# A change to a kernel

A Trainium2 kernel in Tile. Each change is traced through the code before it is run; then its result is given, and at the end why.

## The inputs

The reference program's inputs, by name, type and shape:

~~~text
x: float32 [8, 112, 256]
ctx_512: float32 [8, 375, 128]
L0_attn_Wih_q: float32 [1024, 256]
L0_attn_Whh_q: float32 [1024, 256]
L0_attn_b_q: float32 [1024]
L0_attn_Wih_k: float32 [1024, 256]
L0_attn_Whh_k: float32 [1024, 256]
L0_attn_b_k: float32 [1024]
L0_attn_Wq1: float32 [64, 256]
L0_attn_bq1: float32 [64]
L0_attn_Wq2: float32 [1024, 64]
L0_attn_bq2: float32 [1024]
L0_attn_Wk1: float32 [64, 256]
L0_attn_bk1: float32 [64]
L0_attn_Wk2: float32 [256, 64]
L0_attn_bk2: float32 [256]
L0_attn_Wv: float32 [256, 256]
L0_attn_bv: float32 [256]
L0_attn_Wo: float32 [256, 1024]
L0_xattn_Wq: float32 [256, 256]
L0_xattn_bq: float32 [256]
L0_xattn_Wk: float32 [128, 256]
L0_xattn_bk: float32 [256]
L0_xattn_Wv: float32 [128, 256]
L0_xattn_bv: float32 [256]
L0_ffn_w_gate: int32 [768, 256]
L0_ffn_w_up: int32 [768, 256]
L0_ffn_w_down: int32 [256, 768]
L1_attn_Wq: float32 [256, 256]
L1_attn_bq: float32 [256]
L1_attn_Wk: float32 [256, 256]
L1_attn_bk: float32 [256]
L1_attn_Wv: float32 [256, 256]
L1_attn_bv: float32 [256]
L1_attn_Wo: float32 [256, 256]
L1_attn_bo: float32 [256]
L1_xattn_Wq: float32 [256, 256]
L1_xattn_bq: float32 [256]
L1_xattn_Wk: float32 [128, 256]
L1_xattn_bk: float32 [256]
L1_xattn_Wv: float32 [128, 256]
L1_xattn_bv: float32 [256]
L1_xattn_Wo: float32 [256, 256]
L1_xattn_bo: float32 [256]
L1_ffn_gate_w: float32 [9, 256]
L1_ffn_dyn_gate_w: float32 [8, 128, 256]
L1_ffn_dyn_up_w: float32 [8, 128, 256]
L1_ffn_dyn_down_w: float32 [8, 256, 128]
L1_ffn_sh_gate_w: float32 [1, 512, 256]
L1_ffn_sh_up_w: float32 [1, 512, 256]
L1_ffn_sh_down_w: float32 [1, 256, 512]
L2_attn_Wq: float32 [256, 1024]
L2_attn_Wk: float32 [256, 512]
L2_attn_Wv: float32 [256, 512]
L2_attn_Wo: float32 [1024, 256]
L2_xattn_ln1_g: float32 [256]
L2_xattn_ln1_b: float32 [256]
L2_xattn_ln2_g: float32 [256]
L2_xattn_ln2_b: float32 [256]
L2_xattn_a1_wq: float32 [16, 256, 32]
L2_xattn_a1_wk: float32 [16, 256, 32]
L2_xattn_a1_wv: float32 [16, 256, 32]
L2_xattn_a1_li1_w: float32 [512, 256]
L2_xattn_a1_li1_b: float32 [256]
L2_xattn_a1_lnx_g: float32 [256]
L2_xattn_a1_lnx_b: float32 [256]
L2_xattn_a1_lny_g: float32 [256]
L2_xattn_a1_lny_b: float32 [256]
L2_xattn_a1_ln3_g: float32 [256]
L2_xattn_a1_ln3_b: float32 [256]
L2_xattn_a1_li2_w: float32 [256, 1024]
L2_xattn_a1_li2_b: float32 [1024]
L2_xattn_a1_li3_w: float32 [1024, 256]
L2_xattn_a1_li3_b: float32 [256]
L2_xattn_a2_wq: float32 [16, 256, 32]
L2_xattn_a2_wk: float32 [16, 128, 32]
L2_xattn_a2_wv: float32 [16, 128, 32]
L2_xattn_a2_li1_w: float32 [512, 256]
L2_xattn_a2_li1_b: float32 [256]
L2_xattn_a2_lnx_g: float32 [256]
L2_xattn_a2_lnx_b: float32 [256]
L2_xattn_a2_lny_g: float32 [128]
L2_xattn_a2_lny_b: float32 [128]
L2_xattn_a2_ln3_g: float32 [256]
L2_xattn_a2_ln3_b: float32 [256]
L2_xattn_a2_li2_w: float32 [256, 1024]
L2_xattn_a2_li2_b: float32 [1024]
L2_xattn_a2_li3_w: float32 [1024, 256]
L2_xattn_a2_li3_b: float32 [256]
L2_ffn_w1_w: float32 [1024, 256]
L2_ffn_w1_s: float32 [1024]
L2_ffn_w2_w: float32 [1024, 256]
L2_ffn_w2_s: float32 [1024]
L2_ffn_h1_w: float32 [1024, 1024]
L2_ffn_h1_s: float32 [1024]
L2_ffn_h2_w: float32 [1024, 1024]
L2_ffn_h2_s: float32 [1024]
L2_ffn_w3_w: float32 [256, 1024]
L2_ffn_w3_s: float32 [256]
L3_attn_Wp: float32 [256, 40]
L3_attn_bp: float32 [40]
L3_attn_Wv: float32 [256, 256]
L3_attn_Wo: float32 [256, 256]
L3_xattn_Wq: float32 [256, 256]
L3_xattn_Wkv: float32 [512, 128]
L3_xattn_Wo: float32 [256, 256]
L3_ffn_gate_w: float32 [1024, 256]
L3_ffn_up_w: float32 [1024, 256]
L3_ffn_down_w: float32 [256, 1024]
L3_ffn_s_in: float32 [1]
L3_ffn_s_in_down: float32 [1]
~~~

## The kernel

This version passes the check below. Parts that the changes do not touch are left out, as marked.

~~~python
from contextlib import ExitStack
import numpy as np
import concourse.bass as bass
import concourse.tile as tile
from concourse import bass_isa, mybir
from concourse._compat import with_exitstack
F32 = mybir.dt.float32
I32 = mybir.dt.int32
BF16 = mybir.dt.bfloat16
AF = mybir.ActivationFunctionType
ALU = mybir.AluOpType
AX = mybir.AxisListType
ET = mybir.EngineType
PSUM = bass.MemoryType.PSUM
P = 128
S, NB, D = 112, 8, 256
T = S * NB
HT = T // 2
HB = NB // 2
CTX, CH, NCH, DC = 375, 125, 3, 128
# ... lines 21 to 25 left out
def _fm(w):
    k, n = w.shape
    return w.reshape(k // P, P, n).transpose(1, 0, 2).reshape(P, -1)
def _col(v):
    return v.reshape(-1, P).T
def _row(v):
    return np.broadcast_to(v[None, :], (P, v.shape[0]))
def _spread(w, hd=16, to=32):
    k = w.shape[0]
    out = np.zeros((k, 16, to), w.dtype)
    out[:, :, :hd] = w.reshape(k, 16, hd)
    return out.reshape(k, 16 * to)
_SLOTS = [8 * (n // 2) + 2 * j + n % 2 for n in range(4) for j in range(4)]
def _slots(w):
    return w.reshape(-1, 16, 16)[:, _SLOTS].reshape(w.shape)
def _halves(w):
    out = np.zeros((w.shape[0], 4, 4, 2, 16), w.dtype)
    a = w.reshape(-1, 16, 16)[:, _SLOTS].reshape(-1, 4, 4, 16)
    for n in range(4):
        out[:, n, :, n % 2] = a[:, n]
    return out.reshape(-1, 512)
# ... lines 47 to 53 stand in the diff
    return w.reshape(2, 2, 4, 64, *rest).swapaxes(1, 2).reshape(1024, *rest)
def _down(w):
    return w.transpose(0, 2, 1).reshape(-1, D)
def _weights(inp):
    def g(layer):
        return lambda name: inp[f"{layer}_{name}"]
    a, xa, f = g("L0_attn"), g("L0_xattn"), g("L0_ffn")
    blobs = [
        [("l0a_ih_q", _fm(_gates(a("Wih_q")).T))],
        [("l0a_hh_q", _fm(_gates(a("Whh_q")).T))],
        [("l0a_ih_k", _fm(_gates(a("Wih_k")).T))],
        [("l0a_hh_k", _fm(_gates(a("Whh_k")).T))],
        [("l0a_b_q", _row(_gates(a("b_q")))), ("l0a_b_k", _row(_gates(a("b_k"))))],
        [
            ("l0a_wq2", _pairs(a("Wq2")).T),
            ("l0a_wk2", a("Wk2").T),
            ("l0a_wq1", _fm(a("Wq1").T)),
            ("l0a_wk1", _fm(a("Wk1").T)),
            ("l0a_bv", _row(a("bv"))),
        ],
        [
# ... lines 75 to 92 left out
    gate = np.concatenate([f("dyn_gate_w").reshape(-1, D), f("sh_gate_w").reshape(-1, D)]).T
    up = np.concatenate([f("dyn_up_w").reshape(-1, D), f("sh_up_w").reshape(-1, D)]).T
    down = np.concatenate([_down(f("dyn_down_w")), _down(f("sh_down_w"))])
# ... lines 96 to 115 left out
    for j in range(3):
        cols = slice(512 * j, 512 * j + 512)
        blobs.append([(f"l1f_gate{j}", _fm(gate[:, cols])), (f"l1f_up{j}", _fm(up[:, cols]))])
    for j in range(2):
        blobs.append([(f"l1f_down{j}", _fm(down[768 * j : 768 * j + 768]))])
# ... lines 121 to 127 left out
    def heads(w):
        return w.transpose(1, 0, 2).reshape(w.shape[1], -1)
# ... lines 130 to 160 left out
    for n in ("h1", "h2"):
        for j in range(4):
            blobs.append([(f"l2f_{n}_{j}", _fm(f(f"{n}_w")[256 * j : 256 * j + 256].T))])
    blobs.append([("l2f_w3", _fm(f("w3_w").T))])
    v2 = [(f"l2f_{n}_s", _col(f(f"{n}_s"))) for n in ("w1", "w2", "h1", "h2")]
    for pf in ("a1", "a2"):
        for n in ("lnx_g", "lnx_b", "lny_g", "lny_b", "ln3_g", "ln3_b", "li2_b"):
            v2.append((f"{pf}_{n}", _col(xa(f"{pf}_{n}"))))
# ... lines 169 to 180 left out
            ("l3x_wv", _slots(wkv[:, D:])),
            ("l2f_w3_s", _row(inp["L2_ffn_w3_s"])),
        ],
        [("l3x_wo", _fm(_spread(_slots(xa("Wo"))).T))],
    ]
    raw = [_fm(f("gate_w")), _fm(f("up_w")), _fm(f("down_w"))]
    v3 = [
        ("l3f_s_in", np.broadcast_to(f("s_in")[None, :], (P, 1))),
        ("l3f_s_in_down", np.broadcast_to(f("s_in_down")[None, :], (P, 1))),
    ]
    return blobs, ints, raw, v0 + v1 + v2 + v3
def _constants():
    f32 = np.float32
    i = np.arange(S)
    le = (i[:, None] <= i[None, :]).astype(f32)
    d = i[:, None] - i[None, :]
    k = np.where(np.abs(d) <= 3, np.exp(-(d.astype(f32) ** 2) / f32(2.0 * 0.4**2)), 0).astype(f32)
    local = k / (k.sum(axis=-1, keepdims=True) + f32(1e-10))
    inv = (1.0 / 10000.0 ** (np.arange(0, 128, 2, dtype=f32) / f32(128))).astype(f32)
    ang = np.outer(inv, i.astype(f32)).astype(f32)
# ... lines 201 to 207 stand in the diff
        ("causal", np.where(le.T > 0, f32(0), f32(NEG))),
        ("le", le),
        ("gt", 1 - le),
        ("localT", f32(1.0 - 0.6) * local.T),
        ("cos", np.concatenate([cos, cos])),
        ("sin", np.concatenate([sin, -sin])),
        ("ones", np.ones((S, S), f32)),
        ("pick", pick.reshape(P, 512)),
        ("sums", sums),
        ("first", np.broadcast_to(np.arange(8, 0, -1, dtype=f32)[None], (P, 8))),
    ]
def _lay(parts, cols=None):
    at, where = 0, {}
    width = cols or sum(a.shape[1] for _, a in parts)
    out = np.zeros((P, width), np.float32)
    for name, a in parts:
        assert a.dtype == np.float32, name
        out[: a.shape[0], at : at + a.shape[1]] = a
        where[name] = (at, *a.shape)
        at += a.shape[1]
    assert at <= width
    return out, where, at
def _pack(inp):
    blobs, ints, raw, vec = _weights(inp)
    laid = [_lay(b, COLS) for b in blobs]
    where = {n: (i, *w) for i, (_, ws, _) in enumerate(laid) for n, w in ws.items()}
    v, vw, _ = _lay(vec)
    c, cw, _ = _lay(_constants())
    arrays = {
        "in_x": np.ascontiguousarray(inp["x"]),
        "in_ctx": np.ascontiguousarray(inp["ctx_512"].reshape(NB * CTX, DC)),
        "in_ctxT": np.ascontiguousarray(inp["ctx_512"].reshape(NB * CTX, DC).T),
        "in_w": np.stack([a for a, _, _ in laid]),
        "in_wint": np.stack(ints),
        "in_wq": np.stack(raw),
# ... lines 243 to 245 left out
    return arrays, (where, [n for _, _, n in laid], vw, cw)
class _Ring:
    def __init__(self, nc, pool, src, where, used):
        self.nc, self.pool, self.src, self.where, self.used = nc, pool, src, where, used
        self.tiles, self.dead = [], 0
        self.load()
    def load(self):
        while len(self.tiles) < min(len(self.used), self.dead + NBUF):
# ... lines 254 to 257 left out
            self.tiles.append(t)
# ... lines 259 to 261 left out
    def __call__(self, name, k=None):
        i, at, rows, cols = self.where[name]
        assert self.dead <= i < len(self.tiles), name
        ap = self.tiles[i][:rows, at : at + cols]
        return ap if k is None else ap.rearrange("p (k n) -> p k n", k=k)
class _Kernel:
    def __init__(self, ctx, tc, args, plan):
# ... lines 269 to 271 left out
        pool = ctx.enter_context(tc.tile_pool(name="keep", bufs=1))
        self.small = ctx.enter_context(tc.tile_pool(name="small", bufs=4))
        ring = ctx.enter_context(tc.tile_pool(name="ring", bufs=NBUF))
# ... lines 275 to 278 left out
        nv, ncst = args["in_vec"].shape[1], args["in_const"].shape[1]
# ... lines 280 to 289 left out
    def c(self, name):
        at, rows, cols = self.cw[name]
        return self.cst[:rows, at : at + cols]
    def v(self, name, i=0):
        at, rows, _ = self.vw[name]
        return self.vec[:rows, at + i : at + i + 1]
    def t(self, pool, shape, tag, dt=F32):
        self.n += 1
        return pool.tile(shape, dt, tag=tag, name=f"{tag}_{self.n}")
    def cp(self, out, in_):
# ... lines 300 to 302 left out
        else:
            self.nc.scalar.copy(out, in_)
    def mm(self, out, pairs):
        for i, (lhsT, rhs) in enumerate(pairs):
# ... lines 307 to 333 left out
    def normalise(self, src, dst, rows=S, n=NB, twice=False):
        mv, rs = self.stats(src, rows, n, twice)
        for i in range(n):
            self.nc.vector.tensor_scalar(
                dst[:rows, i, :], src[:rows, i, :], mv[:rows, i, 0:1], rs[:, i : i + 1],
                ALU.subtract, ALU.mult,
            )
    def transposed(self, src, ps, evac, halves=(0, 1), tag="tr"):
        for half in halves:
            for kc in range(2):
                evac(self.turned(src, ps, kc, half, tag), kc, half)
    def ln_T(self, ps, half=None, tag="tr"):
        for h in (0, 1) if half is None else (half,):
            bs = slice(h * HB, (h + 1) * HB)
            self.normalise(self.x[:, bs, :], self.xn[:, bs, :], n=HB)
            for kc in range(2):
                self.cp(self.xnT[:, kc, h * HT : (h + 1) * HT], self.turned(self.xn, ps, kc, h, tag))
    def turned(self, src, ps, kc, half, tag="tr"):
        tp = self.t(ps, [P, 512], tag)
        for j in range(HB):
            self.nc.tensor.transpose(
                tp[:, j * S : (j + 1) * S],
                src[:S, half * HB + j, kc * P : (kc + 1) * P],
# ... lines 357 to 359 left out
    def tokens(self, b, src=None):
        src = self.xnT if src is None else src
        return [src[:, k, b * S : (b + 1) * S] for k in range(src.shape[1])]
    def add_to_x(self, b, ps, row=None):
        nc = self.nc
        if row is not None:
            nc.gpsimd.tensor_tensor(self.x[:S, b, :], self.x[:S, b, :], row[:S, :], ALU.add)
        nc.vector.tensor_tensor(self.x[:S, b, :], ps, self.x[:S, b, :], ALU.add)
    def softmax_rows(self, sc, work, heads, scale, mask=None):
# ... lines 369 to 372 left out
        if mask is not None:
# ... lines 374 to 376 left out
        nc.vector.tensor_tensor(e, src, mx[:, :, None].to_broadcast([S, heads, S]), ALU.subtract)
        nc.scalar.activation(e, e, AF.Exp, scale=scale)
        return e
    def heads_T(self, e, work, ps, heads, mask=None):
# ... lines 381 to 386 left out
        if mask is None:
# ... lines 388 to 391 left out
    def scores(self, ps, qk):
        sc = self.t(ps, [P, 512], "sc")
        for j, (q, k) in enumerate(qk):
            self.mm(sc[:S, j * S : (j + 1) * S], [(q, k)])
        return sc[:S, : len(qk) * S].rearrange("p (h t) -> p h t", h=len(qk))
    def out_T(self, o, work, ps, cols):
        n = cols // P
        oT = self.t(work, [P, n, S], "oT")
        for c0 in range(0, n, 4):
            m = min(4, n - c0)
            tp = self.t(ps, [P, 512], "tr")
            for j in range(m):
                c = c0 + j
                self.nc.tensor.transpose(
                    tp[:, j * S : (j + 1) * S], o[:S, c * P : (c + 1) * P], self.ident[:S, :S]
                )
            self.cp(oT[:, c0 : c0 + m, :], tp[:, : m * S].rearrange("p (c s) -> p c s", c=m))
        return [oT[:, c, :] for c in range(n)]
    def project(self, ps, b, o_T, wo):
        out = self.t(ps, [P, 512], "mm")[:S, :D]
        self.mm(out, [(o, wo[:, c, :]) for c, o in enumerate(o_T)])
        return out
    def self_psum(self, ctx):
        return ctx.enter_context(self.tc.tile_pool(name="ps_self", bufs=2, space=PSUM))
    def l0_attn(self):
        nc, tc, w = self.nc, self.tc, self.w
        with ExitStack() as outer:
            keep = outer.enter_context(tc.tile_pool(name="l0a", bufs=1))
# ... lines 420 to 426 stand in the diff
                wv = w("l0a_wv", 2)
                nc.gpsimd.memset(vv[:S, :, :, 64:65], 1.0)
                bv = w("l0a_bv").rearrange("p (h d) -> p h d", h=4)
                for b in range(NB):
                    pm = self.t(ps, [P, 512], "mm")[:S, :D]
                    self.mm(pm, [(x, wv[:, k, :]) for k, x in enumerate(self.tokens(b))])
                    nc.vector.tensor_tensor(
                        vv[:S, b, :, :64], pm.rearrange("p (h d) -> p h d", h=4), bv[:S], ALU.add
                    )
            self.l0_attend(hs, vv)
        w.done("l0a_bv")
    def ln_T_mm(self, ps, xs):
        self.normalise(self.x, self.xn)
        for half in range(2):
            for kc in range(2):
                tp = self.t(ps, [P, 512], "mm")
                for j in range(HB):
                    self.nc.tensor.transpose(
                        tp[:, j * S : (j + 1) * S],
                        self.xn[:S, half * HB + j, kc * P : (kc + 1) * P],
                        self.ident[:S, :S],
# ... lines 448 to 529 stand in the diff
        with ExitStack() as ctx:
            acts = ctx.enter_context(tc.tile_pool(name="l0a_q", bufs=1))
            work = ctx.enter_context(tc.tile_pool(name="l0a_w", bufs=2))
            ps = self.self_psum(ctx)
            for half in range(2):
                bs = slice(half * HB, (half + 1) * HB)
                hid = []
                for l, name in ((0, "q"), (1, "k")):
                    pm = self.t(ps, [P, 512], "mm")[:64, :HT]
                    w1 = w(f"l0a_w{name}1", 2)
                    self.mm(
                        pm,
                        [(w1[:, k, :], hs[:, :, l, k, bs].rearrange("p t b -> p b t")) for k in range(2)],
                    )
                    h = self.t(acts, [64, HT], f"hid{name}")
                    nc.scalar.activation(h, pm, AF.Relu, bias=self.v(f"l0a_b{name}1"))
                    hid.append(h)
                qT = self.t(acts, [P, 8, HT], "qT")
                kT = self.t(acts, [P, 2, HT], "kT")
                for out, h, n, name, scale in ((qT, hid[0], 8, "q", 0.125), (kT, hid[1], 2, "k", 1.0)):
                    w2 = w(f"l0a_w{name}2")
# ... lines 551 to 556 left out
                for j in range(HB):
                    b = half * HB + j
                    cols = slice(j * S, (j + 1) * S)
                    o = self.t(work, [P, 16, 64], "o")
                    for g in range(4):
                        r = slice((g % 2) * 64, (g % 2) * 64 + 64)
# ... lines 563 to 571 left out
                    oT = self.out_T(o.rearrange("p h d -> p (h d)"), work, ps, 1024)
                    self.add_to_x(b, self.project(ps, b, oT, wo))
    def divided(self, out, av, hd, factor=None):
        nc = self.nc
        n = out.shape[1]
        ri = self.t(self.small, [P, 16], "ri")[:S, :n]
        nc.vector.reciprocal(ri, av[:, :, hd])
        if factor is not None:
# ... lines 580 to 583 left out
    def l0_xattn(self):
        nc, tc, w = self.nc, self.tc, self.w
        with ExitStack() as ctx:
            acts = ctx.enter_context(tc.tile_pool(name="l0x", bufs=1))
            work = ctx.enter_context(tc.tile_pool(name="l0x_w", bufs=2))
            ps = ctx.enter_context(tc.tile_pool(name="ps_l0x", bufs=2, space=PSUM))
# ... lines 590 to 593 left out
            for half in range(2):
                cols = slice(half * HT, (half + 1) * HT)
# ... lines 596 to 599 left out
            for b in range(NB):
                cT = self.ctxT[:, b * CTX : (b + 1) * CTX]
                kT = self.t(work, [P, 2, CTX], "kT")
                for c in range(2):
                    pm = self.t(ps, [P, 512], "mm")[:, :CTX]
                    self.mm(pm, [(wk[:, c * P : (c + 1) * P], cT)])
                    nc.scalar.activation(kT[:, c, :], pm, AF.Identity, bias=self.v("l0x_bk", c))
                vb = self.t(work, [P, NCH, D], "vb")
                for c in range(NCH):
                    pm = self.t(ps, [P, 512], "mm")[:CH, :D]
                    self.mm(pm, [(cT[:, c * CH : (c + 1) * CH], wv)])
                    nc.vector.tensor_tensor(vb[:CH, c, :], pm, bv[:CH, :], ALU.add)
                sc = self.t(ps, [P, 512], "sc")[:S, :CTX]
                self.mm(sc, [(q, kT[:, c, :]) for c, q in enumerate(self.tokens(b, qT))])
# ... lines 614 to 616 left out
                nc.scalar.activation(e, sc, AF.Exp, bias=nm)
# ... lines 618 to 637 left out
    def l0_ffn(self):
        nc, tc = self.nc, self.tc
        with ExitStack() as ctx:
            wp = ctx.enter_context(tc.tile_pool(name="l0f_w", bufs=1))
            acts = ctx.enter_context(tc.tile_pool(name="l0f", bufs=2))
            ps = ctx.enter_context(tc.tile_pool(name="ps_l0f", bufs=2, space=PSUM))
            ws = []
            for i in range(3):
# ... lines 646 to 649 left out
                ws.append(wf)
# ... lines 651 to 653 left out
            for half in range(2):
                hT = self.t(acts, [P, 6, HT], "hT")
                for c in range(6):
                    gu = self.gate_up(ps, wg, wu, slice(c * P, (c + 1) * P), half)
                    sg = self.t(acts, [P, HT], "sg")
                    nc.scalar.activation(sg, gu[:, 0, :HT], AF.Silu)
                    nc.vector.tensor_tensor(hT[:, c, :], gu[:, 1, :HT], sg, ALU.mult)
                self.ffn_out(ps, hT, [wd[:, c, :] for c in range(6)], half)
    def gate_up(self, ps, wg, wu, cols, half):
        gu = self.t(ps, [P, 2, 512], "gu")
        toks = slice(half * HT, (half + 1) * HT)
        for i, m in enumerate((wg, wu)):
            self.mm(gu[:, i, :HT], [(m[:, k, cols], self.xnT[:, k, toks]) for k in range(2)])
        return gu
    def ffn_out(self, ps, hT, wd, half):
        for j in range(HB):
            pm = self.t(ps, [P, 512], "mm")[:S, :D]
            self.mm(pm, [(hT[:, c, j * S : (j + 1) * S], m) for c, m in enumerate(wd)])
            self.add_to_x(half * HB + j, pm)
    def head_scores(self, ps, q, k, hd):
        sc = [self.t(ps, [P, 512], f"s{j}")[:S, : 4 * S].rearrange("p (c t) -> p c t", c=4) for j in range(4)]
        for c in range(4):
            for j in range(4):
                r = slice(32 * j, 32 * j + hd)
                self.mm(sc[j][:, c, :], [(q(r, c), k(r, c))])
        return sc
    def shifts(self, sc, nm, at):
        for j in range(4):
            self.nc.vector.tensor_reduce(nm[:S, :, j, at], sc[j], AX.X, ALU.max, negate=True)
# ... lines 683 to 689 left out
    def weighted(self, ps, eT, vb):
        av = self.t(ps, [P, 512], "av")[:, : 4 * S].rearrange("p (c s) -> p c s", c=4)
        for c in range(4):
            for j in range(4):
                self.nc.tensor.matmul(
                    av[32 * j : 32 * j + 32, c, :], vb[:S, 4 * c + j, :], eT[j][:, c, :],
                    start=True, stop=True, skip_group_check=True,
                )
        return av
    def l1_attn(self):
# ... lines 700 to 702 left out
        with ExitStack() as ctx:
            acts = ctx.enter_context(tc.tile_pool(name="l1a", bufs=1))
            work = ctx.enter_context(tc.tile_pool(name="l1a_w", bufs=2))
            ps1 = ctx.enter_context(tc.tile_pool(name="ps1_l1a", bufs=1, space=PSUM))
            ps = ctx.enter_context(tc.tile_pool(name="ps_l1a", bufs=2, space=PSUM))
# ... lines 708 to 715 left out
            def query_key(half, c, which):
                cols = slice(half * HT, (half + 1) * HT)
# ... lines 718 to 721 left out
            def value(b):
                pm = self.t(ps, [P, 512], "mm")[:S, :D]
                self.mm(pm, [(x, wv[:, k, :]) for k, x in enumerate(self.tokens(b))])
# ... lines 725 to 728 left out
            def score(b):
                cols = slice(b * S, (b + 1) * S)
# ... lines 731 to 736 left out
            def exponent(b):
                cols = slice(b * S, (b + 1) * S)
                qa = qas.pop(b)
                sT = self.head_scores(ps1, lambda r, c: kT[r, c, cols], lambda r, c: qa[r, c, :], 17)
                eTs[b] = []
                for j in range(4):
                    eT = self.t(work, [P, 4, S], f"eT{j}")[:S]
                    nc.scalar.activation(eT, sT[j], AF.Exp)
                    eTs[b].append(eT)
            def attend(b):
                av = self.weighted(ps1, eTs.pop(b), vbs[b % 2])
                oTs[b] = self.t(work, [P, 4, S], "oT")
                nc.scalar.copy(oTs[b], av)
# ... lines 750 to 763 left out
            def divide(b):
                tp = self.chunks_T(ps1, wides.pop(b))
                nc.vector.tensor_tensor(oTs[b], tp, oTs[b], ALU.mult)
                nc.vector.tensor_tensor(oTs[b], lvs.pop(b), oTs[b], ALU.add)
            def result(b):
                oT = oTs.pop(b)
                self.add_to_x(b, self.project(ps, b, [oT[:, c, :] for c in range(4)], wo), bo)
# ... lines 771 to 776 left out
            with tc.manual_schedule(engines={ET.PE, ET.DVE, ET.Activation}):
# ... lines 778 to 796 left out
    def cross(self, name, cT, qsrc, wq, wk, wv, wo, hd, scale, finish, ctx, bq=None, bk=None, bv=None):
        nc, tc = self.nc, self.tc
        acts = ctx.enter_context(tc.tile_pool(name=f"{name}_q", bufs=1))
        work = ctx.enter_context(tc.tile_pool(name=f"{name}_w", bufs=2))
        ps1 = ctx.enter_context(tc.tile_pool(name=f"ps1_{name}", bufs=1, space=PSUM))
        ps = ctx.enter_context(tc.tile_pool(name=f"ps_{name}", bufs=2, space=PSUM))
        ps4 = ctx.enter_context(tc.tile_pool(name=f"ps4_{name}", bufs=4, space=PSUM))
# ... lines 804 to 811 left out
        def key(b, c):
# ... lines 813 to 815 left out
            self.mm(pm, [(wk[:, c * P : (c + 1) * P], cT[:, b * CTX : (b + 1) * CTX])])
            if bk is None:
                nc.scalar.copy(keys[b][:, c, :], pm)
            else:
                nc.scalar.activation(keys[b][:, c, :], pm, AF.Identity, bias=self.v(bk, c))
        def value(b, i):
            pm = self.t(ps1, [P, 512], "mm")[:CH, : 16 * hd]
            at = b * CTX + i * CH
            self.mm(pm, [(cT[:, at : at + CH], wv)])
            src, dst = pm.rearrange("p (h d) -> p h d", h=16), values[b % 2][:CH, i, :, :hd]
            if bv is None:
# ... lines 827 to 830 left out
        def query(half, c):
            cols = slice(half * HT, (half + 1) * HT)
            pm = self.t(ps1, [P, 512], "mm")[:, :HT]
            self.mm(pm, [(wq[:, k, c * P : (c + 1) * P], self.xnT[:, k, cols]) for k in range(2)])
            if bq is None:
# ... lines 836 to 839 left out
        def score(b, c):
            toks = slice(b * S, (b + 1) * S)
            es[b, c] = [self.t(ps4, [P, 512], "sc")[:S, :CTX] for _ in range(4)]
            for j, sc in enumerate(es[b, c]):
                r = slice(32 * j, 32 * j + 32)
                self.mm(sc, [(qT[r, c, toks], keys[b][r, c * nk // 4, :])])
        def exponent(b, c):
            if c == 0 and not dense:
                sums[b] = self.t(self.small, [P, 16], "xsu")[:S]
            for j, sc in enumerate(es[b, c]):
# ... lines 850 to 852 left out
                at = 4 * c + j
                if dense:
                    nc.scalar.activation(e, sc, AF.Exp, bias=nm)
                else:
                    nc.scalar.activation(e, sc, AF.Exp, bias=nm, accum_out=sums[b][:, at : at + 1])
                es[b, c][j] = e
        def turn(b, c, j):
# ... lines 860 to 867 left out
            if j % 2:
                nc.scalar.copy(eT, src)
# ... lines 870 to 872 left out
        def attend(b, c):
            if c == 0:
                avs[b] = self.t(ps1, [P, 512], "av")
            for i in range(NCH):
                for j in range(4):
                    nc.tensor.matmul(
# ... lines 879 to 883 left out
                        skip_group_check=True,
                    )
            if c == 3:
                oTs[b] = self.t(work, [P, 4, S], "xoT")
                nc.scalar.copy(oTs[b], avs.pop(b)[:, : 4 * S].rearrange("p (c s) -> p c s", c=4))
# ... lines 889 to 898 left out
        def divide(b):
# ... lines 900 to 906 left out
            oT = oTs[b]
            nc.vector.tensor_tensor(oT, tp[:, : 4 * S].rearrange("p (c s) -> p c s", c=4), oT, ALU.mult)
# ... lines 909 to 918 left out
        steps = [(b, c) for b in range(NB) for c in range(4)]
        with tc.manual_schedule(engines={ET.PE, ET.DVE, ET.Activation}):
            score(0, 0)
            exponent(0, 0)
            for n, (b, c) in enumerate(steps):
# ... lines 924 to 931 left out
                if n + 1 < len(steps):
                    score(*steps[n + 1])
                turn(b, c, 3)
                if n + 1 < len(steps):
                    exponent(*steps[n + 1])
# ... lines 937 to 962 left out
    def l1_ffn(self):
        nc, tc, w = self.nc, self.tc, self.w
        with ExitStack() as ctx:
            acts = ctx.enter_context(tc.tile_pool(name="l1f", bufs=1))
            work = ctx.enter_context(tc.tile_pool(name="l1f_w", bufs=2))
            ps = ctx.enter_context(tc.tile_pool(name="ps_l1f", bufs=2, space=PSUM))
            self.ln_T(ps)
            route = self.route(ps, acts)
            gw = next(route)
# ... lines 972 to 974 left out
            hTs = [self.t(acts, [P, 12, HT], f"hT{half}") for half in range(2)]
# ... lines 976 to 978 left out
            def weights(half, gw):
                toks = slice(half * HT, (half + 1) * HT)
# ... lines 981 to 985 left out
                nc.scalar.copy(wT[:, toks], tp[:9, :HT])
                for c in range(9):
                    yield
# ... lines 989 to 992 left out
            steps = []
            with tc.manual_schedule(engines={ET.PE, ET.DVE, ET.Activation}):
                for half in range(2):
                    for c in range(12):
                        gu = self.gate_up(ps, gates[c // 4], ups[c // 4], slice((c % 4) * P, (c % 4 + 1) * P), half)
                        sg = self.t(work, [P, HT], "sg")
                        nc.scalar.activation(sg, gu[:, 0, :HT], AF.Silu)
                        if gw is None:
                            gw = next(route)
                        elif not steps:
                            steps = [weights(0, gw), weights(1, gw)]
                        nc.vector.tensor_tensor(hTs[half][:, c, :], gu[:, 1, :HT], sg, ALU.mult)
                        for _ in range(2):
                            if steps:
                                next(steps[0], None)
                for half in range(2):
                    for _ in steps[half]:
                        pass
                    for j in range(HB):
                        pm = self.t(ps, [P, 512], "mm")[:S, :D]
                        self.mm(pm, [(hTs[half][:, c, j * S : (j + 1) * S], m) for c, m in enumerate(down)])
                        if half == 0:
                            for _ in range(4):
                                next(steps[1], None)
                        self.add_to_x(half * HB + j, pm)
        w.done("l1f_down1")
    def route(self, ps, pool):
# ... lines 1020 to 1022 left out
        for b in range(NB):
            self.mm(pl[:, b, :], [(x, rt[:, k, :]) for k, x in enumerate(self.tokens(b))])
# ... lines 1025 to 1032 left out
        yield
# ... lines 1034 to 1038 left out
        tt(pr, dyn, bc(m), ALU.subtract)
        nc.scalar.activation(pr, pr, AF.Exp)
        yield
# ... lines 1042 to 1052 left out
        yield
# ... lines 1054 to 1056 left out
        first = self.c("first")[:S][:, None, :].to_broadcast([S, NB, 8])
        for r in range(4):
# ... lines 1059 to 1061 left out
            tt(sel, sel, first, ALU.mult)
            nc.vector.tensor_reduce(best, sel, AX.X, ALU.max)
            tt(sel, sel, bc(best), ALU.is_equal)
            ex, mu, at = t3("ex"), t2("mu"), t2("at")
            tt(ex, left, bc(top), ALU.subtract)
            nc.scalar.activation(ex, ex, AF.Exp)
            nc.vector.scalar_tensor_tensor(at, top, -1.0, top, ALU.mult, ALU.max)
            tt(fac, ab, bc(at), ALU.max)
            nc.vector.tensor_scalar(fac, fac, TINY, None, ALU.max)
            nc.vector.reciprocal(fac, fac)
            tt(num, bc(top), dyn, ALU.subtract)
            tt(num, num, fac, ALU.mult)
            nc.vector.tensor_scalar(num, num, 0.2, None, ALU.is_le)
            yield
# ... lines 1076 to 1088 left out
            yield
# ... lines 1090 to 1092 left out
        mk, before = t3("mk", 9), t3("before")
# ... lines 1094 to 1097 left out
        yield
        for b in range(1, NB):
            tt(before[:, b, :], before[:, b - 1, :], mk[:, b - 1, 0:8], ALU.add)
        yield
        pc = self.t(ps, [P, 512], "mm")[:S, :64].rearrange("p (b e) -> p b e", b=NB)
        self.mm(pc, [(self.c("le"), md), (self.c("ones"), before)])
        cap = max(int(np.ceil(T / 8 * 1.25)), 4)
# ... lines 1105 to 1111 left out
        tt(ml, ml, bc(m, 9), ALU.subtract)
        nc.scalar.activation(ml, ml, AF.Exp)
        yield
# ... lines 1115 to 1120 left out
        yield ml
    def l2_attn(self):
        nc, tc, w = self.nc, self.tc, self.w
        wq, wk, wv, wo = w("l2a_wq", 2), w("l2a_wk", 2), w("l2a_wv", 2), w("l2a_wo", 8)
        scale = float(1.0 / np.sqrt(np.float32(128)))
        cos, sin = (self.c(n)[:, None, :].to_broadcast([P, HB, S]) for n in ("cos", "sin"))
        with ExitStack() as ctx:
            acts = ctx.enter_context(tc.tile_pool(name="l2a", bufs=1))
# ... lines 1129 to 1131 left out
            for half in range(2):
                toks = slice(half * HT, (half + 1) * HT)
# ... lines 1134 to 1149 left out
                for j in range(HB):
                    b = half * HB + j
                    cols = slice(j * S, (j + 1) * S)
                    vb = self.t(work, [P, 4, P], "vb")
                    pm = self.t(ps, [P, 512], "mm")[:S]
                    self.mm(pm, [(x, wv[:, k, :]) for k, x in enumerate(self.tokens(b))])
                    self.cp(vb[:S], pm.rearrange("p (h d) -> p h d", h=4))
                    o = self.t(work, [P, 8, P], "o")
                    for g in range(2):
                        hs = range(g * 4, g * 4 + 4)
                        sc = self.scores(ps, [(qT[:, h, cols], kT[:, h // 2, cols]) for h in hs])
# ... lines 1161 to 1164 left out
                        for i, h in enumerate(hs):
# ... lines 1166 to 1169 left out
                    oT = self.out_T(o.rearrange("p h d -> p (h d)"), work, ps, 1024)
                    self.add_to_x(b, self.project(ps, b, oT, wo))
# ... lines 1172 to 1177 left out
    def affine_norm(self, src, dst, g, bias, half, twice=False):
        nc = self.nc
        bs = slice(half * HB, (half + 1) * HB)
        self.normalise(src[:, bs, :], dst[:, bs, :], n=HB, twice=twice)
        for b in range(half * HB, (half + 1) * HB):
            on = nc.gpsimd if b % 2 else nc.vector
            on.tensor_tensor(dst[:S, b, :], dst[:S, b, :], g[:S, :], ALU.mult)
            on.tensor_tensor(dst[:S, b, :], dst[:S, b, :], bias[:S, :], ALU.add)
        self.normalise(dst[:, bs, :], self.xn[:, bs, :], n=HB)
    def affine_T(self, out, pf, ln):
        def evac(tp, kc, half):
            self.nc.vector.tensor_scalar(
                out[:, kc, half * HT : (half + 1) * HT], tp,
                self.v(f"{pf}_{ln}_g", kc), self.v(f"{pf}_{ln}_b", kc), ALU.mult, ALU.add,
            )
        return evac
    def l2_xattn(self):
        nc, tc, w = self.nc, self.tc, self.w
        with ExitStack() as outer:
            keep = outer.enter_context(tc.tile_pool(name="l2x", bufs=1))
            x1 = self.t(keep, [P, NB, D], "x1")
            xo = self.t(keep, [P, NB, D], "xo")
            g, bias = w("l2x_ln1_g"), w("l2x_ln1_b")
            self.a1_attend(x1, xo, lambda half: self.affine_norm(self.x, x1, g, bias, half, twice=True))
            yT = self.t(outer.enter_context(tc.tile_pool(name="a2", bufs=1)), [P, NB * CTX], "yT")
            with tc.tile_pool(name="a2_c", bufs=1) as pool:
# ... lines 1204 to 1216 left out
    def attended(self, xo, x1, bias, b, ps):
        nc = self.nc
        nc.gpsimd.tensor_tensor(xo[:S, b, :], x1[:S, b, :], bias[:S, :], ALU.add)
        nc.vector.tensor_tensor(xo[:S, b, :], ps, xo[:S, b, :], ALU.add)
    def a1_attend(self, x1, xo, norm):
# ... lines 1222 to 1225 left out
        with ExitStack() as ctx:
            acts = ctx.enter_context(tc.tile_pool(name="a1", bufs=1))
# ... lines 1228 to 1299 left out
            def result(b):
                oT = oTs.pop(b)
# ... lines 1302 to 1356 left out
    def mha_mlp(self, pf, xo, meanwhile=None):
        nc, tc, w = self.nc, self.tc, self.w
        li2, li3, b3 = w(f"{pf}_li2", 2), w(f"{pf}_li3", 8), w(f"{pf}_li3_b")
        with ExitStack() as ctx:
            acts = ctx.enter_context(tc.tile_pool(name=f"{pf}_m", bufs=2))
            ps = ctx.enter_context(tc.tile_pool(name=f"ps_{pf}m", bufs=2, space=PSUM))
            for half in range(2):
                bs = slice(half * HB, (half + 1) * HB)
                self.normalise(xo[:, bs, :], self.xn[:, bs, :], n=HB)
                self.transposed(self.xn, ps, self.affine_T(self.xnT, pf, "ln3"), (half,))
            for half in range(2):
                toks = slice(half * HT, (half + 1) * HT)
                hT = self.t(acts, [P, 8, HT], "hT")
# ... lines 1370 to 1387 left out
    def l2_ffn(self):
        nc, tc, w = self.nc, self.tc, self.w
        with ExitStack() as ctx:
            acts = ctx.enter_context(tc.tile_pool(name="l2f", bufs=2))
# ... lines 1392 to 1398 left out
            hT = self.t(acts, [P, 8, T], "hT")
            for half in range(2):
                toks = slice(half * HT, (half + 1) * HT)
                for c in range(8):
                    gu = self.gate_up(ps, w1, w2, slice(c * P, (c + 1) * P), half)
                    sg = self.t(work, [P, HT], "sg")
# ... lines 1405 to 1409 left out
            for n in ("h1", "h2"):
                src, hT = hT, self.t(acts, [P, 8, T], "hT")
# ... lines 1412 to 1431 left out
    def l3_attn(self):
# ... lines 1433 to 1436 left out
        with ExitStack() as ctx:
            acts = ctx.enter_context(tc.tile_pool(name="l3a", bufs=1))
# ... lines 1439 to 1455 left out
            def tree(half):
# ... lines 1457 to 1459 left out
                at, n = 0, 2
                for d in range(1, 5):
# ... lines 1462 to 1467 left out
                    at, n = at + n, 2 * n
# ... lines 1469 to 1521 left out
            def result(b):
                oT = oTs.pop(b)
# ... lines 1524 to 1562 left out
    def quantise(self, pool, src, dst, rows, n, gs, amax=None):
# ... lines 1564 to 1596 left out
    def l3_weights(self, pool, ps):
# ... lines 1598 to 1602 left out
        def rounded(i, nk, no):
# ... lines 1604 to 1607 left out
            top, gs = (self.t(pool, [P, 1], n) for n in ("top", "gs"))
# ... lines 1609 to 1614 left out
            flat = wqs[i].rearrange("p o k -> p (o k)")
# ... lines 1616 to 1618 left out
        def turned(i, nk, no):
# ... lines 1620 to 1636 left out
    def l3_ffn(self):
# ... lines 1638 to 1640 left out
        with ExitStack() as ctx:
            acts = ctx.enter_context(tc.tile_pool(name="l3f", bufs=1))
# ... lines 1643 to 1655 left out
            for half in range(2):
                bs = slice(half * HB, (half + 1) * HB)
                flat = [a[:S, bs, :].rearrange("p b d -> p (b d)") for a in (self.xn, xq)]
# ... lines 1659 to 1668 left out
            for b0 in range(0, NB, 2):
                hid = self.t(work, [P, 2, 1024], "hid")[:S]
                for j in range(2):
                    xb = self.tokens(b0 + j, xqT)
                    for i in range(2):
# ... lines 1674 to 1677 left out
                        sg = self.t(work, [P, 512], "sg")[:S]
# ... lines 1679 to 1683 left out
                flat = [a.rearrange("p b d -> p (b d)") for a in (hid, hq)]
                self.quantise(pool, *flat, S, 2048, s_down[:S])
                for j in range(2):
# ... lines 1687 to 1691 left out
                    hT = self.t(work, [P, 8, S], "hqT", BF16)
# ... lines 1693 to 1725 left out
~~~

## The check

Each version is built for the chip and then run in the instruction-level simulator with its race detector on. The run must end, and the outputs must be finite and agree with the reference within bounds. A version can fail by a data race, a semaphore race, a deadlock, NaN or inf, wrong values, a read of memory that it has not written, or a refusal by the build. The simulator fills memory that was never written with NaN and refuses most reads of bytes that still belong to an earlier tile. Tile gives a tile its slot at its first write; tiles of one tag take their slots in the order in which the code first writes them, while other ready work may be reordered; a deadlock over slots is found when the kernel is built. The race detector takes semaphore waits and drains, with what follows from them, as order. Queue order serves between TensorE's matmuls and transposes, except in the row-tile case below; on another engine it does not order a compute instruction's write after an earlier compute instruction's read, whatever the distance. It also counts as data races, when nothing orders them, two engines on one PSUM bank and 32-partition quadrant, reads included; two matmuls from different row tiles of one tiling mode into one bank and quadrant; and two Pool instructions in which different Q7 cores both read or both write the same 16 partitions, the cores being counted from each operand's start partition. A wait on an engine's compute instruction covers its earlier compute instructions. Most reads of SBUF or PSUM bytes last written under another tensor's name are refused, padding included.

## Change 1, to the kernel above

~~~diff
--- before.py
+++ after.py
@@ -47,7 +47,7 @@
 _SHIFT = np.tile(np.arange(32) == 16, 16).astype(np.float32)
 def _gates(w):
     i, f, g, o = np.split(w, 4, axis=0)
-    a = np.stack([i, f, o, g]).reshape(4, 2, 4, 32, *w.shape[1:])
+    a = np.stack([g, i, f, o]).reshape(4, 2, 4, 32, *w.shape[1:])
     return np.moveaxis(a, 2, 0).reshape(1024, *w.shape[1:])
 def _pairs(w):
     rest = w.shape[1:]
@@ -201,7 +201,7 @@
     cos, sin = np.cos(ang), np.sin(ang)
     pick = np.zeros((P, 16, 32), f32)
     for r in range(16):
-        pick[16 * np.arange(8) + r, r, np.arange(8)] = 1
+        pick[8 * r + np.arange(8), r, np.arange(8)] = 1
     sums = (np.arange(P)[:, None] == 32 * np.arange(4)[None, :] + 16).astype(f32)
     return [
         ("ident", np.eye(P, dtype=f32)),
@@ -420,7 +420,7 @@
             hs = self.t(keep, [P, S, 2, 2, NB], "hs")
             vv = self.t(keep, [P, NB, 4, 65], "vv")
             with tc.tile_pool(name="ps_l0a", bufs=2, space=PSUM) as ps:
-                xs = self.t(keep, [P, 2, S // 16, NB, 16], "xs")
+                xs = self.t(keep, [P, 2, S // 16, 16, NB], "xs")
                 self.ln_T_mm(ps, xs)
                 self.lstm(hs, xs, ps)
                 w.done("l0a_b_k")
@@ -448,82 +448,122 @@
                     )
                 bs = slice(half * HB, (half + 1) * HB)
                 self.nc.vector.tensor_copy(
-                    xs[:, kc, :, bs, :].rearrange("p m b r -> p b m r"),
+                    xs[:, kc, :, :, bs].rearrange("p m r b -> p b m r"),
                     tp[:, :HT].rearrange("p (b m r) -> p b m r", b=HB, r=16),
                 )
                 self.nc.scalar.copy(self.xnT[:, kc, half * HT : (half + 1) * HT], tp[:, :HT])
     def lstm(self, hs, xs, ps0):
         nc, tc = self.nc, self.tc
         G = range(4)
+        PARTS = ((0, 128), (128, 64), (192, 64))
         whh = [self.w("l0a_hh_q", 2), self.w("l0a_hh_k", 2)]
         wih = [self.w("l0a_ih_q", 2), self.w("l0a_ih_k", 2)]
         bias = [self.w("l0a_b_q"), self.w("l0a_b_k")]
-        pick = self.c("pick").rearrange("p (r m) -> p r m", r=16)
-        with tc.tile_pool(name="ps_lstm", bufs=2, space=PSUM) as ps, tc.tile_pool(
+        with tc.tile_pool(name="ps_lstm", bufs=1, space=PSUM) as ps, tc.tile_pool(
             name="lstm", bufs=2
         ) as work, tc.tile_pool(name="lstm_c", bufs=1) as cpool:
-            xw = self.t(cpool, [P, 2, S // 16, 1024], "xw")
+            pick = self.c("pick").rearrange("p (r m) -> p r m", r=16)
+            add3 = self.t(cpool, [P, 4, 32], "add3", BF16)
+            for i in range(3):
+                nc.vector.tensor_copy(add3[32 * i : 32 * i + 32], pick[:32, :4, :])
             cell = [self.t(cpool, [P, 64], f"cell{l}") for l in range(2)]
-            def inputs(m, l, half):
-                cols = slice(512 * half, 512 * half + 512)
-                pm = self.t(ps0, [P, 512], "mm")
-                steps = [xs[:, k, m, :, :].rearrange("p b r -> p (b r)") for k in range(2)]
+            first = [self.t(cpool, [P, 1024], f"xw{l}") for l in range(2)]
+            cuts, moved = {}, {}
+            def projected(pm, m, l, cols):
+                steps = [xs[:, k, m, :, :].rearrange("p r b -> p (r b)") for k in range(2)]
                 self.mm(pm, [(x, wih[l][:, k, cols]) for k, x in enumerate(steps)])
-                nc.vector.tensor_tensor(xw[:, l, m, cols], pm, bias[l][:, cols], ALU.add)
-            def from_inputs(t, l):
-                g = self.t(ps, [P, 256], f"g{l}")
+            def inputs(m, l, q):
+                cols = slice(128 * q, 128 * q + 128)
+                pm = self.t(ps0, [P, 512], "mm")[:, :128]
+                for i in range(2):
+                    projected(pm[:, 64 * i : 64 * i + 64], m, l, slice(128 * q + 64 * i, 128 * q + 64 * i + 64))
+                    if i == 0:
+                        yield
+                x = self.t(work, [P, 128], "x")
+                nc.vector.tensor_tensor(x, pm, bias[l][:, cols], ALU.add)
+                if q == 0:
+                    cuts[l] = self.t(cpool, [P, 3, 1024], f"xc{l}", BF16)
+                for i in range(3):
+                    yield
+                    part = cuts[l][:, i, cols]
+                    if i == 2:
+                        nc.gpsimd.tensor_copy(part, x)
+                    else:
+                        nc.scalar.copy(part, x)
+                        nc.gpsimd.tensor_tensor(x, x, part, ALU.subtract)
+                if q == 7:
+                    moved[m, l] = self.t(work, [P, 4, 1024], f"xm{l}", BF16)
+                    for i in range(3):
+                        for r in range(4):
+                            nc.sync.dma_start(
+                                moved[m, l][32 * i : 32 * i + 32, r, :], cuts[l][32 * r : 32 * r + 32, i, :]
+                            )
+            def product(g, lhsT, rhs, l, part, start, stop):
+                at, n = PARTS[part]
                 for j in G:
                     nc.tensor.matmul(
-                        g[32 * j : 32 * j + 32, :],
-                        pick[:, t % 16, :],
-                        xw[:, l, t // 16, 256 * j : 256 * j + 256],
-                        start=True,
-                        stop=t == 0,
-                        skip_group_check=True,
+                        g[32 * j : 32 * j + lhsT.shape[1], :], lhsT, rhs[:, 256 * j + at : 256 * j + at + n],
+                        start=start, stop=stop, skip_group_check=True,
                     )
-                return g
+            def from_inputs(t, l):
+                gs = [self.t(ps, [P, 512], f"g{l}{part}")[:, :n] for part, (_, n) in enumerate(PARTS)]
+                m, r = t // 16, t % 16
+                for part, g in enumerate(gs):
+                    if m == 0:
+                        product(g, pick[:, r, :], first[l], l, part, True, t == 0)
+                    else:
+                        product(g, add3[:96, r % 4, :], moved[m, l][:96, r // 4, :], l, part, True, False)
+                return gs
             for l in range(2):
                 for half in range(2):
-                    inputs(0, l, half)
-            later = [(m, l, half) for m in range(1, S // 16) for l in range(2) for half in range(2)]
-            gs = [from_inputs(0, l) for l in range(2)]
-            hT = [None, None]
-            for t in range(S):
-                for l in range(2):
-                    g = gs[l]
+                    cols = slice(512 * half, 512 * half + 512)
+                    pm = self.t(ps0, [P, 512], "mm")
+                    projected(pm, 0, l, cols)
+                    nc.vector.tensor_tensor(first[l][:, cols], pm, bias[l][:, cols], ALU.add)
+            later = [(m, l, q) for m in range(1, S // 16) for l in range(2) for q in range(8)]
+            running = []
+            hT, turned = [None, None], [None, None]
+            def state(t, l):
+                cT, oT = turned[l]
+                th = self.t(work, [P, 2, NB], f"th{l}")
+                nc.scalar.activation(th, cT[:, :, :NB], AF.Tanh)
+                hT[l] = self.t(work, [P, 2, NB], f"hT{l}")
+                nc.vector.tensor_tensor(hT[l], oT[:, :, :NB], th, ALU.mult)
+                nc.gpsimd.tensor_copy(hs[:, t, l, :, :], hT[l])
+            with tc.manual_schedule(engines={ET.PE, ET.DVE, ET.Activation}):
+                gs = [from_inputs(0, 0), None]
+                for n in range(2 * S):
+                    t, l = n // 2, n % 2
                     if t > 0:
-                        for c in range(2):
-                            for j in G:
-                                nc.tensor.matmul(
-                                    g[32 * j : 32 * j + 32, :],
-                                    hT[l][:, c, :],
-                                    whh[l][:, c, 256 * j : 256 * j + 256],
-                                    start=False,
-                                    stop=c == 1,
-                                    skip_group_check=True,
-                                )
-                    if t + 1 < S:
-                        gs[l] = from_inputs(t + 1, l)
-                    sg = self.t(work, [P, 256], f"sg{l}")
-                    nc.scalar.activation(sg[:, :192], g[:, :192], AF.Sigmoid)
-                    nc.scalar.activation(sg[:, 192:], g[:, 192:], AF.Tanh)
-                    ig, fg, og, gg = (sg[:, 64 * i : 64 * i + 64] for i in range(4))
-                    if t == 0:
-                        nc.vector.tensor_tensor(cell[l], ig, gg, ALU.mult)
-                    else:
+                        for part, g in enumerate(gs[l]):
+                            for c in range(2):
+                                product(g, hT[l][:, c, :], whh[l][:, c, :], l, part, False, c == 1)
+                    ga, gf, go = gs[l]
+                    if n + 1 < 2 * S:
+                        gs[1 - l] = from_inputs((n + 1) // 2, 1 - l)
+                    sg = self.t(work, [P, 4, 64], f"sg{l}")
+                    flat = sg.rearrange("p g u -> p (g u)")
+                    gg, ig, fg, og = (sg[:, i, :] for i in range(4))
+                    nc.scalar.activation(flat[:, :64], ga[:, :64], AF.Tanh)
+                    if n > 0:
+                        state((n - 1) // 2, 1 - l)
+                    nc.scalar.activation(flat[:, 64:128], ga[:, 64:], AF.Sigmoid)
+                    tmp = self.t(work, [P, 64], f"tmp{l}") if t > 0 else cell[l]
+                    nc.vector.tensor_tensor(tmp, ig, gg, ALU.mult)
+                    nc.scalar.activation(flat[:, 128:192], gf, AF.Sigmoid)
+                    nc.scalar.activation(flat[:, 192:], go, AF.Sigmoid)
+                    if t > 0:
                         nc.vector.tensor_tensor(cell[l], cell[l], fg, ALU.mult)
-                        tmp = self.t(work, [P, 64], f"tmp{l}")
-                        nc.vector.tensor_tensor(tmp, ig, gg, ALU.mult)
                         nc.vector.tensor_tensor(cell[l], cell[l], tmp, ALU.add)
-                    th = self.t(work, [P, 64], f"th{l}")
-                    nc.scalar.activation(th, cell[l], AF.Tanh)
-                    h = self.t(work, [P, 64], f"h{l}")
-                    nc.vector.tensor_tensor(h, og, th, ALU.mult)
-                    hT[l] = self.t(work, [P, 2, 32], f"hT{l}")
-                    nc.vector.transpose(hT[l].rearrange("p c b -> p (c b)"), h)
-                    nc.gpsimd.tensor_copy(hs[:, t, l, :, :], hT[l][:, :, :NB])
-                if t % 4 == 2 and later:
-                    inputs(*later.pop(0))
+                    turned[l] = [self.t(work, [P, 2, 32], f"{i}T{l}") for i in "co"]
+                    nc.vector.transpose(turned[l][0].rearrange("p c b -> p (c b)"), cell[l])
+                    nc.vector.transpose(turned[l][1].rearrange("p c b -> p (c b)"), og)
+                    for _ in range(2 if n < 16 else 1):
+                        running = [r for r in running if next(r, r) is not r]
+                        if later and (n < 16 or n % 2 == 0):
+                            running.append(inputs(*later.pop(0)))
+                            next(running[-1])
+                state(S - 1, 1)
     def l0_attend(self, hs, vv):
         nc, tc, w = self.nc, self.tc, self.w
         wo = w("l0a_wo", 8)
~~~

### Trace

1. The diff, hunk by hunk.
   - `_gates`: gate order becomes g, i, f, o.
   - `_constants`: `pick` rows go from 16b+r to 8r+b.
   - `xs`: becomes [P, 2, 7, 16, NB], and its evacuation copy is rearranged to match.
   - `lstm` pools: `ps_lstm` has bufs=1 with tags g00, g01, g02, g10, g11, g12. `work` has bufs=2 with tags x, xm0, xm1, sg, th, hT, cT, oT, tmp. `cpool` has bufs=1 with add3, cell, xw, xc0, xc1.
   - `inputs` becomes a generator that projects, cuts into three BF16 parts, and at q == 7 moves them by DMA into `moved`.
   - `product` and `from_inputs` write three PSUM tiles per layer.
   - The main loop runs 224 half steps under `manual_schedule` for PE, DVE and Activation. The gate transposes now come before tanh.

2. Gate layout. `np.stack([g, i, f, o]).reshape(4, 2, 4, 32, ...)` with axis 2 moved first gives, per j, 256 columns at 64·gate + 32·c + u. `PARTS` cuts these into 0..127 (g, i), 128..191 (f) and 192..255 (o). The activations put Tanh on `ga[:, :64]`, Sigmoid on `ga[:, 64:]`, `gf` and `go`, and the unpacking is `gg, ig, fg, og`. All of this agrees.

3. Step selection. The `xs` columns are now "(r b)", so projected row 8r+b is step r, batch b. `pick[8 * r + np.arange(8), r, np.arange(8)] = 1` selects exactly that row. For m > 0, step r = 13 takes `add3[:96, 1, :]`, which is one at rows 32i + 8 + b, and `moved[:96, 3, :]`, whose rows 32i.. hold cuts rows 96..127. Row 96+8+b equals 8·13+b. The three parts sum, so the values are right. Rows 96..127 of `add3` and `moved` are never written, and `[:96]` never reads them.

4. PSUM space and bits. Six tags times one buffer is six banks, and "mm" in `ps0` is two, so eight in all. In a g tile each j writes its own quadrant: the start matmul writes 32 rows and the recurrent ones write 8, `32 * j + lhsT.shape[1]`. The Trainium skill's PSUM page gives `has_written` per quadrant and column, so the start=False adds find their bits set. Rows 8..31 of each quadrant hold the zeros of the selector. K=96 and K=128 both start at row 0, so no two row tiles with different starts meet.

5. Can the bufs=1 g tiles block? At half step n, `gs[1 - l] = from_inputs((n + 1) // 2, 1 - l)` needs the activations of n-1 on that layer's tiles. Those stand earlier in program order. At n=2, `hT[0]` comes from `state(0, 0)`, called at n=1. At n=3, `hT[1]` comes from `state(0, 1)` at n=2. The last call, `state(S - 1, 1)`, completes layer 1. These edges all point backwards.

6. Generator rhythm. Resume 1 projects the first half. Resume 2 projects the second half and writes x. Resume 3 does the i=0 copy on ScalarE, resume 4 does i=1, and resume 5 does i=2 on Pool plus the DMAs when q == 7. `later` has 6·2·8 = 96 entries, indexed 16(m-1)+8l+q. For n < 16 two are started per half step, so 32 (m=1 and m=2) are started by n=15. Afterwards entry 32+k starts at n=16+2k, with one resume per half step.

7. Tag x, two slots. In the early phase entry k writes x at its resume 2 while entry k-2 is at resume 4, so the last reader of x(k-2) is one round later in the program. That reader is `nc.gpsimd.tensor_copy(part, x)`. Pool is outside the manual engines, and this copy needs only x's earlier Pool and ScalarE work. It can be moved ahead, so this is not a cycle. The pm tiles are released by the DVE add in the next round, which precedes the third allocation.

8. The same question for `xm0` (bufs=2) and `xc0` (bufs=1). `moved[1, 0]` takes slot A; it is filled by entry 7, started at n=3, whose resume 5 comes four rounds later, at n=5. `moved[2, 0]` takes slot B and is filled by entry 23, started at n=11. `moved[3, 0]` comes from entry 39, started at n=16+14=30, with resume 5 at n=34. Its first write is the sync DMA, and it needs slot A.

9. When is slot A free? `product(g, add3[:96, r % 4, :], moved[m, l][:96, r // 4, :], ...)` reads `moved[1, 0]` for t=16..31. Step t=31 of layer 0 is issued with (n+1)//2 = 31 and 1-l = 0, which is n=61. So the DMAs that read `cuts` of (3, 0) cannot run before PE's work of n=61.

10. When is the next `xc0` tile first written? Entry 48 is (4, 0, 0). It starts at n=16+32=48, is at resume 2 at n=49, where `cuts[l] = self.t(cpool, [P, 3, 1024], f"xc{l}", BF16)` makes the tile, and reaches resume 3 at n=50. There `nc.scalar.copy(part, x)` is the first write. The tag has one slot, still held by (3, 0) until `nc.sync.dma_start(moved[m, l]..., cuts[l]...)` has read it.

11. Closing the chain. The ScalarE copy at n=50 waits for the (3, 0) DMAs. Those DMAs wait for slot A, which PE releases at n=61. PE's instructions at n=61 stand behind its recurrent products of n=51..61, which need `hT` from `state`, and `state` needs `nc.scalar.activation(th, ...)`. Those tanh instructions stand after the n=50 copy on ScalarE. `manual_schedule(engines={ET.PE, ET.DVE, ET.Activation})` keeps the written order on ScalarE and PE, so neither the copy can be deferred nor PE's reads advanced. This is a cycle.

12. Does an earlier m avoid it? `cuts` for (2, 0) needs only the `moved[1, 0]` DMA, into an empty slot. `cuts` for (3, 0), first written at n=18, needs the `moved[2, 0]` DMA into slot B, also empty. So (4, 0) is the first to block. No freedom of Pool or sync order helps, since the blocked instruction is on ScalarE.

13. Remaining places. The BF16 operands match within each matmul. Casts on ScalarE and Pool write SBUF, and no Pool operand lies in PSUM. The per-partition SBUF swap is 56 KiB of `xw` for 8 KiB `first`, 12 KiB `cuts`, 32 KiB `moved` and small tiles, which is no growth. The `cT` and `oT` transposes are 32×32 blocks, as h was before.

14. Weighing. Layout, arithmetic and PSUM use hold. The slot cycle between xc0, xm0, ScalarE at n=50 and PE at n=61 holds on every schedule that keeps the manual order, and it would be found while building. The forecast is a deadlock; the remaining doubt is how strictly the manual order binds.

Verdict before the run: it deadlocks (chance of passing: 9 in 100).

### Result

The version deadlocked.

~~~text
DeadlockException: Deadlock detected!
Tile w8_14237 (needed by I-14238, InstDMACopy from kernel.py::257) is waiting for a slot of tag 'w' of pool 'ring' (bufs=8); all of that tag's slots are held by w0_70, w1_72, w2_74, w3_76, w4_78, w5_80, w6_82, w7_84.
Tile xm0_429_2695 (needed by I-2696, InstDMACopy from kernel.py::498) is waiting for a slot of tag 'xm0' of pool 'lstm' (bufs=2); all of that tag's slots are held by xm0_207_1290, xm0_99_614.
Tile xm1_591_3717 (needed by I-3718, InstDMACopy from kernel.py::498) is waiting for a slot of tag 'xm1' of pool 'lstm' (bufs=2); all of that tag's slots are held by xm1_153_952, xm1_277_1735.
Tile xc0_581_3658 (needed by I-3730, InstTensorCopy from kernel.py::492) is waiting for a slot of tag 'xc0' of pool 'lstm_c' (bufs=1); all of that tag's slots are held by xc0_257_1611.
If the tiles on a line above must be live at the same time, raise bufs= for their tag or give some of them another tag.
  line 1762, in kernel: with tile.TileContext(nc) as tc:
~~~

## Trying a fix

Steps 8 to 11 found it. xm0_429_2695 is `moved[3, 0]`, for which xm0_99_614 and xm0_207_1290 hold both slots. xc0_581_3658 is `cuts` of (4, 0), behind xc0_257_1611, that of (3, 0). The line to mend is the start condition in the loop, since steady production runs too early.

~~~diff
--- before.py
+++ after.py
@@ -561,5 +561,5 @@
                     for _ in range(2 if n < 16 else 1):
                         running = [r for r in running if next(r, r) is not r]
-                        if later and (n < 16 or n % 2 == 0):
+                        if later and (n < 16 or n >= 32 and n % 2 == 0):
                             running.append(inputs(*later.pop(0)))
                             next(running[-1])
~~~

For m of 4 or more, the first `cuts` write of (m, l) now stands at n = 32m-62+16l, after the last read of `moved[m-3, l]` at 32m-67+l. The DMAs stand at 32m-46+16l, before their first use at 32m-1+l; the last of 96 entries starts at n=158. Buffers and space totals are unchanged. What remains is a hidden race or a value fault in the new code, which has not yet run in the simulator. Chance of passing: 80 in 100.

The patched version passed the check.

The run confirms that starting steady production 16 half steps later removes the deadlock. It says nothing of the size of the margin, and the patched version was not run on a chip. The patch cures the fault for the check. It gives up the overlap of new `inputs` entries with n=16 to 31. The m=3, layer 0 DMAs, written at n=50, still wait for n=61; the next `cuts` write now stands at n=66.

## Why change 1 failed

The rule is Tile's: a tile takes its slot at its first write, so that write waits for the last reader of the tile it replaces. The code's order on PE and ScalarE, fixed by `manual_schedule`, and the `bufs` counts decide the case. Before the change `xw` was one tile with room for every step, so its slot was never refilled, and the loop was not under `manual_schedule`.

On a chip. The build stops while the instructions are being ordered, so no program exists and nothing reaches a chip.

The trace in hindsight. One detail of step 11 is false. The recurrent product of n=51 uses the `hT[1]` that `state(24, 1)` makes at n=50, and that tanh is issued before the n=50 copy. Only the products from n=52 on need a tanh that stands after the copy. The cycle holds all the same, because PE's work of n=61 stands behind those. Steps 8 to 10 hold and, with the chain of step 11, decided the case. The message also shows layer 1 waiting, whose entry 47 reaches its DMAs at n=50, before the last read of `moved[1, 1]` at n=62; the trace did not follow that layer. The open doubt of step 14, how strictly the manual order binds, is settled for this build. The layout, arithmetic and PSUM use that steps 2 to 4 accept stand unchanged in the patched version and passed there.

To carry over. Where a producer is interleaved into a manually ordered loop and fills small-`bufs` tags, compute for each refill the half step at which it is issued and the half step at which the old slot's last reader is issued. A refill that comes first may wait, but it must not hold back, directly or through a staging tile, an instruction that the old slot's last reader itself waits for, be it by data or by a fixed engine order.
